# Decoder-layer kernel: reordered per-head projection jobs, earlier query-key products, and a per-chunk table for the next head's projection fill

A Trainium2 kernel in raw Bass, reviewed for correctness before it was run.

## The reference

~~~python
import numpy as np
import jax
import jax.numpy as jnp
def _softmax(x, axis=-1):
    return jax.nn.softmax(x, axis=axis)
def _gelu(x):
    return jax.nn.gelu(x, approximate=True)
def _silu(x):
    return jax.nn.silu(x)
def _sigmoid(x):
    return jax.nn.sigmoid(x)
def _layernorm(x, axis=-1, eps=1e-05):
    m = jnp.mean(x, axis=axis, keepdims=True)
    v = jnp.var(x, axis=axis, keepdims=True)
    return (x - m) / jnp.sqrt(v + eps)
def _scatter_add(tgt, idx, src, axis=0):
    return tgt.at[idx].add(src)
def _segment_sum(src, seg, n):
    return jax.ops.segment_sum(src, seg, n)
kernel_name = 'mk_decoder_preln_d1_seqx_r4_e5970c'
def setup_inputs(seed: int=0):
    np.random.seed(seed)
    _w = jnp.asarray
    def _rec_inputs():
        import jax
        import jax.numpy as jnp
        _rk = jax.random.key(seed)
        x = 7.22e-05 + 1 * jax.random.normal(jax.random.fold_in(_rk, 1), (4, 512, 512), jnp.float32)
        _lenS = 512 - jax.random.randint(jax.random.fold_in(_rk, 7), (4,), 0, max(1, 512 // 4) + 1, jnp.int32)
        _lenS2 = 512 - jax.random.randint(jax.random.fold_in(_rk, 8), (4,), 0, max(1, 512 // 4) + 1, jnp.int32)
        _ctx_1024P = jax.random.normal(jax.random.fold_in(_rk, 11), (4, 16, 256), jnp.float32)
        _ctx_1024c = jax.random.dirichlet(jax.random.fold_in(_rk, 511), 0.3 * jnp.ones((16,), jnp.float32), (4, 512))
        _ctx_1024t = jnp.einsum('bsk,bkd->bsd', _ctx_1024c, _ctx_1024P)
        _ctx_1024t = _ctx_1024t * jax.lax.rsqrt(jnp.mean(jnp.square(_ctx_1024t)) + 1e-12) * 0.953939
        ctx_1024 = 2.81802e-05 + 1.00001 * (_ctx_1024t + 0.3 * jax.random.normal(jax.random.fold_in(_rk, 611), (4, 512, 256), jnp.float32))
        return (x, ctx_1024)
    x, ctx_1024 = _rec_inputs()
    def _L0_attn_setup():
        import jax, jax.numpy as jnp
        import numpy as np
        B, L, IDIM = (1, 256, 512)
        H, DK, DV, K = (16, 128, 128, 4)
        KEY_DIM = H * DK
        VAL_DIM = H * DV
        CONV_DIM = 2 * KEY_DIM + VAL_DIM
        EPS = 1e-06
        def _l2norm(t):
            return t * jax.lax.rsqrt(jnp.sum(t * t, axis=-1, keepdims=True) + EPS)
        key = jax.random.key(seed)
        ks = jax.random.split(key, 8)
        s = 0.02
        x = jax.random.normal(ks[0], (B, L, IDIM), jnp.float32)
        Wqkv = jax.random.normal(ks[1], (IDIM, CONV_DIM), jnp.float32) * s
        Wz = jax.random.normal(ks[2], (IDIM, VAL_DIM), jnp.float32) * s
        Wb = jax.random.normal(ks[3], (IDIM, H), jnp.float32) * s
        Wa = jax.random.normal(ks[4], (IDIM, H), jnp.float32) * s
        conv_w = jax.random.normal(ks[5], (CONV_DIM, 1, K), jnp.float32) * 0.2
        A_log = jnp.log(jax.random.uniform(ks[6], (H,), jnp.float32, 0.1, 16.0))
        dt_bias = jnp.ones((H,), jnp.float32)
        norm_w = jnp.ones((DV,), jnp.float32)
        Wout = jax.random.normal(ks[7], (VAL_DIM, IDIM), jnp.float32) * s
        return dict(x=x, Wqkv=Wqkv, Wz=Wz, Wb=Wb, Wa=Wa, conv_w=conv_w, A_log=A_log, dt_bias=dt_bias, norm_w=norm_w, Wout=Wout)
    _L0_attn_all = _L0_attn_setup()
    _L0_attn_in = {k: v for k, v in _L0_attn_all.items() if k in ('Wqkv', 'Wz', 'Wb', 'Wa', 'conv_w', 'A_log', 'dt_bias', 'norm_w', 'Wout')}
    del _L0_attn_all
    def _L0_xattn_setup():
        import jax, jax.numpy as jnp
        import numpy as np
        key = jax.random.key(seed)
        ks = jax.random.split(key, 6)
        B, L, N, C, D = (8, 128, 512, 256, 128)
        return {'teacher_logits': jax.random.normal(ks[0], (B, L, N), dtype=jnp.float32), 'teacher_features': jax.random.normal(ks[1], (B, N, C), dtype=jnp.float32), 'Wq': jax.random.normal(ks[2], (D, C), dtype=jnp.float32) * (1.0 / np.sqrt(C)), 'bq': jnp.zeros((D,), dtype=jnp.float32), 'Wk': jax.random.normal(ks[3], (D, C), dtype=jnp.float32) * (1.0 / np.sqrt(C)), 'bk': jnp.zeros((D,), dtype=jnp.float32)}
    _L0_xattn_all = _L0_xattn_setup()
    _L0_xattn_in = {k: v for k, v in _L0_xattn_all.items() if k in ('Wq', 'bq', 'Wk', 'bk')}
    del _L0_xattn_all
    def _L0_ffn_setup():
        import jax, jax.numpy as jnp
        import numpy as np
        B, S, D, R, E = (4, 512, 512, 64, 8)
        SCALING = 64.0 / 16.0
        key = jax.random.key(seed)
        k1, k2, k3, k4 = jax.random.split(key, 4)
        x = jax.random.normal(k1, (B, S, D), dtype=jnp.float32)
        A = jax.random.normal(k2, (E, R, D), dtype=jnp.float32) * 0.02
        Bw = jax.random.normal(k3, (E, D, R), dtype=jnp.float32) * 0.02
        Wg = jax.random.normal(k4, (E, D), dtype=jnp.float32) * 0.02
        return {'x': x, 'A': A, 'Bw': Bw, 'Wg': Wg}
    _L0_ffn_all = _L0_ffn_setup()
    _L0_ffn_in = {k: v for k, v in _L0_ffn_all.items() if k in ('A', 'Bw', 'Wg')}
    del _L0_ffn_all
    return {'x': x, 'ctx_1024': ctx_1024, 'L0_attn_Wqkv': _L0_attn_in['Wqkv'], 'L0_attn_Wz': _L0_attn_in['Wz'], 'L0_attn_Wb': _L0_attn_in['Wb'], 'L0_attn_Wa': _L0_attn_in['Wa'], 'L0_attn_conv_w': _L0_attn_in['conv_w'], 'L0_attn_A_log': _L0_attn_in['A_log'], 'L0_attn_dt_bias': _L0_attn_in['dt_bias'], 'L0_attn_norm_w': _L0_attn_in['norm_w'], 'L0_attn_Wout': _L0_attn_in['Wout'], 'L0_xattn_Wq': _L0_xattn_in['Wq'], 'L0_xattn_bq': _L0_xattn_in['bq'], 'L0_xattn_Wk': _L0_xattn_in['Wk'], 'L0_xattn_bk': _L0_xattn_in['bk'], 'L0_ffn_A': _L0_ffn_in['A'], 'L0_ffn_Bw': _L0_ffn_in['Bw'], 'L0_ffn_Wg': _L0_ffn_in['Wg']}
def reference(x, ctx_1024, L0_attn_Wqkv, L0_attn_Wz, L0_attn_Wb, L0_attn_Wa, L0_attn_conv_w, L0_attn_A_log, L0_attn_dt_bias, L0_attn_norm_w, L0_attn_Wout, L0_xattn_Wq, L0_xattn_bq, L0_xattn_Wk, L0_xattn_bk, L0_ffn_A, L0_ffn_Bw, L0_ffn_Wg):
    import jax
    import jax.numpy as jnp
    def _L0_attn_ref(x, Wqkv, Wz, Wb, Wa, conv_w, A_log, dt_bias, norm_w, Wout):
        import jax, jax.numpy as jnp
        import numpy as np
        B, L, IDIM = (1, 256, 512)
        H, DK, DV, K = (16, 128, 128, 4)
        KEY_DIM = H * DK
        VAL_DIM = H * DV
        CONV_DIM = 2 * KEY_DIM + VAL_DIM
        EPS = 1e-06
        def _l2norm(t):
            return t * jax.lax.rsqrt(jnp.sum(t * t, axis=-1, keepdims=True) + EPS)
        b, l, _ = x.shape
        qkv = jnp.einsum('bld,dc->blc', x, Wqkv)
        qkv = jnp.transpose(qkv, (0, 2, 1))
        qkv = jax.lax.conv_general_dilated(qkv, conv_w, window_strides=(1,), padding=[(K - 1, 0)], dimension_numbers=('NCL', 'OIL', 'NCL'), feature_group_count=CONV_DIM)
        qkv = jax.nn.silu(jnp.transpose(qkv, (0, 2, 1)))
        q, k, v = jnp.split(qkv, [KEY_DIM, 2 * KEY_DIM], axis=-1)
        z = jnp.einsum('bld,dv->blv', x, Wz)
        beta = jax.nn.sigmoid(jnp.einsum('bld,dh->blh', x, Wb))
        A = -jnp.exp(A_log)
        dt = jax.nn.softplus(jnp.einsum('bld,dh->blh', x, Wa) + dt_bias)
        g = dt * A
        q = _l2norm(q.reshape(b, l, H, DK))
        k = _l2norm(k.reshape(b, l, H, DK))
        v = v.reshape(b, l, H, DV)
        scale = DK ** (-0.5)
        qs = jnp.transpose(q, (1, 0, 2, 3)) * scale
        ks_ = jnp.transpose(k, (1, 0, 2, 3))
        vs = jnp.transpose(v, (1, 0, 2, 3))
        bs = jnp.transpose(beta, (1, 0, 2))
        gs = jnp.transpose(g, (1, 0, 2))
        M0 = jnp.zeros((b, H, DK, DV), jnp.float32)
        def step(M, inp):
            q_t, k_t, v_t, b_t, g_t = inp
            M = M * jnp.exp(g_t)[..., None, None]
            Mk = jnp.einsum('bhd,bhdv->bhv', k_t, M)
            M = M + jnp.einsum('bhd,bhv->bhdv', k_t, (v_t - Mk) * b_t[..., None])
            o_t = jnp.einsum('bhd,bhdv->bhv', q_t, M)
            return (M, o_t)
        _, out = jax.lax.scan(step, M0, (qs, ks_, vs, bs, gs))
        out = jnp.transpose(out, (1, 0, 2, 3))
        zg = z.reshape(b, l, H, DV)
        rms = jax.lax.rsqrt(jnp.mean(out * out, axis=-1, keepdims=True) + EPS)
        out = out * rms * norm_w * jax.nn.silu(zg)
        out = out.reshape(b, l, VAL_DIM)
        return jnp.einsum('blv,vd->bld', out, Wout)
    def _L0_xattn_ref(teacher_logits, teacher_features, Wq, bq, Wk, bk):
        import jax, jax.numpy as jnp
        import numpy as np
        query = jnp.einsum('bnc,dc->bnd', teacher_features, Wq) + bq
        key = jnp.einsum('bnc,dc->bnd', teacher_features, Wk) + bk
        energy = jnp.einsum('bnd,bmd->bnm', query, key)
        attention = jax.nn.softmax(energy, axis=-1)
        x_m = jnp.einsum('bln,bmn->blm', teacher_logits, attention)
        return x_m
    def _L0_ffn_ref(x, A, Bw, Wg):
        import jax, jax.numpy as jnp
        import numpy as np
        B, S, D, R, E = (4, 512, 512, 64, 8)
        SCALING = 64.0 / 16.0
        bsz, seq_len, dim = x.shape
        xf = x.reshape(-1, dim)
        logits = jnp.einsum('nd,ed->ne', xf, Wg)
        prob = jax.nn.softmax(logits, axis=-1)
        gate = jnp.argmax(prob, axis=-1)
        prob_sel = jnp.take_along_axis(prob, gate[:, None], axis=1)
        mask = jax.nn.one_hot(gate, E, dtype=xf.dtype)
        h = jnp.einsum('nd,erd->ner', xf, A)
        h = h * mask[:, :, None]
        y = jnp.einsum('ner,eor->no', h, Bw)
        y = y * SCALING * prob_sel
        return y.reshape(bsz, seq_len, -1)
    x = x + _L0_attn_ref(_layernorm(x, axis=-1), L0_attn_Wqkv, L0_attn_Wz, L0_attn_Wb, L0_attn_Wa, L0_attn_conv_w, L0_attn_A_log, L0_attn_dt_bias, L0_attn_norm_w, L0_attn_Wout)
    x = x + _L0_xattn_ref(_layernorm(x, axis=-1), ctx_1024, L0_xattn_Wq, L0_xattn_bq, L0_xattn_Wk, L0_xattn_bk)
    x = x + _L0_ffn_ref(_layernorm(x, axis=-1), L0_ffn_A, L0_ffn_Bw, L0_ffn_Wg)
    return x
_drawn_inputs = setup_inputs
def setup_inputs(seed=0):
    import zlib
    import numpy as np
    out = dict(_drawn_inputs(seed))
    spreads = {'L0_attn_dt_bias': (1.0, 0.6),
     'L0_attn_norm_w': (1.0, 0.6),
     'L0_xattn_bq': (0.0, 0.1),
     'L0_xattn_bk': (0.0, 0.8)}
    factors = {'L0_attn_Wb': 4.399, 'L0_attn_Wa': 8.0, 'L0_attn_A_log': 8.0}
    for name, (base, spread) in spreads.items():
        noise = np.random.default_rng([zlib.crc32(name.encode()), seed]).standard_normal(out[name].shape)
        drawn = base * np.exp(spread * noise) if base else spread * noise
        out[name] = jnp.asarray(drawn.astype(out[name].dtype))
    for name, factor in factors.items():
        out[name] = (out[name] * factor).astype(out[name].dtype)
    return out
~~~

## The kernel before

This version passed the check below.

Parts that the change does not touch are left out, as marked.

~~~python
import concourse.bass as bass
from concourse import mybir
from concourse.alu_op_type import AluOpType as ALU
F32 = mybir.dt.float32
F32R = mybir.dt.float32r
U32 = mybir.dt.uint32
ACT = mybir.ActivationFunctionType
AX = mybir.AxisListType
P = 128
B, S, D = 4, 512, 512
H = 16
NC = S // P
ND = D // P
N = B * S
E, R = 8, 64
CTX = 256
NCT = CTX // P
TAPS = 4
BLK = 16
PAIR = 2 * BLK
NPAIR = P // PAIR
UNITS = B * NC
SCALING = 4.0
EPS_LN = 1e-5
EPS_L2 = 1e-6
EPS_RMS = 1e-6
MASKED = -30000.0
K_, V_, Q_, Z_ = range(4)
JOBS = [(kind, b) for kind in (K_, V_) for b in range(B)] + [(kind, b) for b in range(B) for kind in (Q_, Z_)]
NJ = len(JOBS)
AHEAD, FIRST = 7, 2
JOB_BANK = [3 if (kind, b) in ((Q_, 1), (Q_, 3)) else job % 2 for job, (kind, b) in enumerate(JOBS)]
FILL_0, FILL = (0, 4, 4, 4), (5, 4, 4, 3)
def conv_index(kind, b):
    return 4 * kind + b
def layer(nc, x, ctxT, w_heads, w_ba, conv_w, a_log, dt_bias, norm_w, w_out, wqT, bq, wkT, bk, aT, bwT, wgT, out):
    base = (nc.sbuf_base + 63) // 64 * 64
    limit = nc.sbuf_usable_end
    place = {}
    def at(offset, name, shape, dtype=F32):
        size = 4
        for n in shape[1:]:
            size *= n
        assert base + offset + size <= limit, (name, offset, size, limit - base)
        place[name] = (offset, offset + size)
        return nc.alloc_sbuf_tensor_at(name, shape, dtype, offset=base + offset)
    class Plan:
        def __init__(self, start):
            self.end = start
        def __call__(self, name, shape, dtype=F32):
            t = at(self.end, name, shape, dtype)
            self.end = (place[name][1] + 31) // 32 * 32
            return t
    sb = Plan(0)
    ident = sb("ident", [P, P])
    ident_r = sb("ident_r", [P, P], F32R)
    tri = sb("tri", [P, P])
    after_r = sb("after_r", [P, P], F32R)
    ones_r = sb("ones_r", [P, P], F32R)
    neg_r = sb("neg_r", [P, P], F32R)
    upper = sb("upper", [P, P])
    normw = sb("normw", [P, 1])
    consts_end = sb.end
# ... lines 64 to 77 left out
    cvec = sb("cvec", [P, B, NC])
    q_sq = sb("q_sq", [P, B, NC])
    q_eps = sb("q_eps", [P, B, NC])
    o_sq = sb("o_sq", [P, NC, B])
    o_ms = sb("o_ms", [P, NC, B])
# ... lines 83 to 184 left out
    blkN_d = nc.dram_tensor("blkN_d", [NPAIR, UNITS, PAIR, PAIR], F32, kind="Internal").ap()
    blkT_d = nc.dram_tensor("blkT_d", [NPAIR, UNITS, PAIR, PAIR], F32, kind="Internal").ap()
    o_d = nc.dram_tensor("o_d", [H, P, B, NC, P], F32, kind="Internal").ap()
    bank = [nc.alloc_psum_tensor(f"bank{i}", [P, S], F32) for i in range(8)]
# ... lines 189 to 197 left out
    def sem(name):
        sems[name] = nc.alloc_semaphore(name)
# ... lines 200 to 250 left out
    SUB = 2 * (BLK - 1)
    MERGES = 2 * NC
    PE_, ACT_, DVE_, POOL_ = range(4)
    with nc.Block() as block:
        @block.sync
        def _(sp):
# ... lines 257 to 277 left out
            sp.wait_ge(blkT_zero, 16)
            def head(h, more):
                sp.wait_ge(nT_done, 4 * h + 4)
                hold(sp, "sp")
# ... lines 282 to 309 left out
                else:
                    sp.wait_ge(proj_done, NJ * H)
                    sp.wait_ge(wlo_done, 4 * H)
                    sp.wait_ge(vtr_done, 4 * H)
# ... lines 314 to 348 left out
            for c in range(NC):
                load_residual(0, c)
            def batch(b, more):
                load_heads(b, 2)
                load_heads(b, 3)
# ... lines 354 to 369 left out
        def _(pe):
# ... lines 371 to 405 left out
            def proj(kind, b, bk, lo=0, hi=3 * ND):
# ... lines 407 to 409 left out
                if hi == 3 * ND:
                    last.then_inc(proj_done, 1)
            def job_waits(h, job):
                kind, b = JOBS[job]
                if b == 0:
# ... lines 415 to 422 left out
                else:
                    pe.wait_ge(conv_done, 12 * of + conv_index(*before) + 1)
            def whole_job(h, job):
                job_waits(h, job)
                proj(*JOBS[job], JOB_BANK[job])
            for job in range(AHEAD):
# ... lines 429 to 443 left out
            def head(h, first, more):
                for c in range(NC):
# ... lines 446 to 454 left out
                    if c == 1:
                        pe.wait_ge(conv_done, 12 * h + conv_index(V_, 2) + 1)
                    read = (0, 0, 2, 1)[c]
                    pe.wait_ge(ksq_done, 4 * h + read)
# ... lines 459 to 475 left out
                    if c == 0:
                        for job in range(AHEAD, 2 * B):
                            whole_job(h, job)
                def q_transpose(b):
                    pe.wait_ge(silu_done, 12 * h + conv_index(Q_, b) + 1)
                    if b:
                        pe.wait_ge(qsq_done, 4 * h + b)
                    else:
                        pe.wait_ge(ktok_done, 4 * h + 4)
# ... lines 485 to 488 left out
                def v_transpose(b):
                    pe.wait_ge(silu_done, 12 * h + conv_index(V_, b) + 1)
                    if b:
                        pe.wait_ge(nv_done, 4 * h + b)
                    else:
                        pe.wait_ge(og_done, 4 * h)
                    for c in range(NC):
                        last = tr(grid(6)[:, c, :], vT[:, b, c, :], ident[:, :])
                    last.then_inc(vtr_done, 1)
                part = [0]
                def ahead(count):
                    if not more:
                        return
                    for m in range(part[0], min(part[0] + count, AHEAD * 3 * ND)):
                        job, n = divmod(m, 3 * ND)
                        if n == 0:
                            job_waits(h + 1, job)
                        proj(*JOBS[job], JOB_BANK[job], n, n + 1)
                    part[0] += count
                def qk(c):
                    if c == 0:
                        pe.wait_ge(silu_done, 12 * h + 12)
                        pe.wait_ge(nT_done, 4 * h + 4)
                    pe.wait_ge(pT_done, 4 * h + max(c - 1, 0))
                    for b in range(B):
                        last = mm(grid(5 + 2 * (c % 2))[:, b, :], kT[:, b, c, :], qT[:, b, c, :], start=True, stop=True)
                    last.then_inc(qk_mm, 1)
                pe.wait_ge(ktok_done, 4 * h + 3)
                pe.wait_ge(ksq_done, 4 * h + 3)
                for job in range(2 * B, NJ):
                    kind, b = JOBS[job]
                    whole_job(h, job)
                    if kind == Z_:
                        v_transpose(b)
                        if b:
                            q_transpose(b - 1)
                ahead(3 * ND)
                q_transpose(B - 1)
                qk(0)
                qk(1)
                ahead((FIRST - 1) * 3 * ND)
                qk(2)
                qk(3)
                def merge_y(n):
                    level, c = divmod(n, NC)
                    if level == 0:
                        pe.wait_ge(x0_done, 4 * h + c + 1)
                        pe.wait_ge(t32_in, 64 * h + 64)
                    else:
                        pe.wait_ge(x1_done, 4 * h + c + 1)
                        pe.wait_ge(t32_done, 4 * h + c + 1)
                    if n == 0:
                        pe.wait_ge(conv_done, 12 * h + 12)
                        pe.wait_ge(gam_done, 4 * h + 4)
                    if n >= 2:
                        pe.wait_ge(y_copied, MERGES * h + n - 1)
                    for b in range(B):
                        x = x1[:, c % 2, b, :] if level else x0[:, (c + 1) % 2, b, :]
                        last = mm(grid(3 + n % 2)[:, b, :], x, t32[:, b, c, :], start=True, stop=True)
                    last.then_inc(y_mrg, 1)
                def merge_z(n):
                    level, c = divmod(n, NC)
                    pe.wait_ge(y_copied, MERGES * h + n + 1)
                    if level == 0:
                        pe.wait_ge(tT_done, 4 * h + c + 1)
                    if n == 0:
                        pe.wait_ge(pT_done, 4 * h + 4)
                    if n >= 2:
                        pe.wait_ge(merged, MERGES * h + n - 1)
                    for b in range(B):
                        last = mm(grid(5 + 2 * (n % 2))[:, b, :], y1[:, n % 2, b, :], tT[:, b, c, :], start=True, stop=True)
                    last.then_inc(z_mrg, 1)
                merge_y(0)
                for n in range(1, MERGES):
                    merge_y(n)
                    merge_z(n - 1)
                merge_z(MERGES - 1)
                for c in range(NC):
                    fill = FILL if c else FILL_0
                    if c == 0:
                        pe.wait_ge(qsq_done, 4 * h + 4)
                        pe.wait_ge(nv_done, 4 * h + 4)
                    else:
                        pe.wait_ge(s_done, 3 * h + c)
                        pe.wait_ge(kg_done, 3 * h + c)
                        for b in range(B):
                            last = mm(grid(2)[:, b, :], kdT[:, b, c - 1, :], state[:, c % 2, b, :], start=True, stop=True)
                        last.then_inc(ks_mm, 1)
                        ahead(fill[0])
                        pe.wait_ge(rhs_done, 3 * h + c)
                    pe.wait_ge(merged, MERGES * h + NC + c + 1)
                    for b in range(B):
                        last = mm(grid(3)[:, b, :], tT[:, b, c, :], nv[:, b, c, :], start=True, stop=True)
                    last.then_inc(w1_mm, 1)
                    ahead(fill[1])
                    pe.wait_ge(w1_done, 4 * h + c + 1)
                    pe.wait_ge(x2_only, 2 * h + 2)
                    for b in range(B):
                        last = mm(grid(2)[:, b, :], nT[:, b, c, :], w1[:, c % 2, b, :], start=True, stop=True)
                    last.then_inc(v_mm, 1)
                    ahead(fill[2])
                    pe.wait_ge(vv_done, 4 * h + c + 1)
                    for b in range(B):
                        last = mm(grid(3)[:, b, :], tT[:, b, c, :], vv[:, b, :], start=True, stop=True)
                    last.then_inc(tv_mm, 1)
                    if c:
                        out_transpose(h, c - 1)
                    ahead(fill[3])
                    pe.wait_ge(w_done, 4 * h + c + 1)
                    if c < 3:
# ... lines 599 to 757 left out
        def _(act):
# ... lines 759 to 773 left out
            with act.Fori(1, B) as b:
                tokens(b)
            def split(h, kind):
                act.wait_ge(raw_in[kind % 2], 32 * h + 16 * (kind // 2) + 16)
                fn(w_hi[:, kind % 2, :, :], w_raw[:, kind % 2, :, :], ACT.Copy).then_inc(whi_done, 1)
# ... lines 779 to 790 left out
            def taps_of(h, kind):
                fn(cw[:, kind, :], cw_all[:, kind, h, :], ACT.Copy).then_inc(cw_ready, 1)
            def tap(h, kind, b):
                job = JOBS.index((kind, b))
                act.wait_ge(proj_done, NJ * h + job + 1)
                fn(dest(kind, b), grid(JOB_BANK[job]), ACT.Copy, scale=cw[:, kind, TAPS - 1:TAPS]).then_inc(tap_done, 1)
            def silu(h, kind, b):
                act.wait_ge(conv_done, 12 * h + conv_index(kind, b) + 1)
                fn(dest(kind, b), dest(kind, b), ACT.Silu).then_inc(silu_done, 1)
# ... lines 800 to 809 left out
            tap(0, V_, 2)
            act.wait_ge(proj_done, 4)
            split(0, Q_)
            def head(h, more):
# ... lines 814 to 818 left out
                for c in range(NC):
# ... lines 820 to 829 left out
                    if c == 2:
                        act.wait_ge(proj_done, NJ * h + 8)
                        split(h, Z_)
                    if c == 1:
                        tap(h, V_, 3)
                def q_squares(b):
                    act.wait_ge(qtr_done, 4 * h + b + 1)
                    if b:
                        act.wait_ge(qsq_done, 4 * h + b)
                    else:
                        act.wait_ge(ksq_done, 4 * h + 4)
                    for c in range(NC):
                        last = fn(vv[:, c, :], grid(2)[:, c, :], ACT.Square, accum_out=q_sq[:, b, c:c + 1])
                    last.then_inc(qsq_done, 1)
                def z_silu(b):
                    job = JOBS.index((Z_, b))
                    act.wait_ge(proj_done, NJ * h + job + 1)
                    if b == 0:
                        act.wait_ge(og_done, 4 * h)
                    fn(zT[:, b, :, :], grid(JOB_BANK[job]), ACT.Silu).then_inc(z_done, 1)
                def merge_blocks(c):
                    act.wait_ge(nT_done, 4 * h + c + 1)
                    if c < 2:
                        act.wait_ge(y_mrg, MERGES * h)
                    else:
                        act.wait_ge(y_mrg, MERGES * h + NC + c - 1)
                    for s in (0, P // 2):
                        rows, cols = slice(s, s + PAIR), slice(s + PAIR, s + 2 * PAIR)
                        last = fn(x1[rows, c % 2, :, cols], nT[rows, :, c, cols], ACT.Copy)
                    last.then_inc(x1_done, 1)
                def rhs0(b):
                    act.wait_ge(vtr_done, 4 * h + b + 1)
                    if b == 0:
                        act.wait_ge(knorm_done, h + 1)
                        act.wait_ge(rhs_done, 3 * h)
                        act.wait_ge(w1_mm, 4 * h)
                    for c in range(NC):
                        last = fn(nv[:, b, c, :], grid(6)[:, c, :], ACT.Copy, scale=k_norm[:, b, c:c + 1])
                    last.then_inc(nv_done, 1)
                tap(h, Q_, 0)
                silu(h, V_, 0)
                silu(h, V_, 1)
                silu(h, V_, 2)
                z_silu(0)
                silu(h, V_, 3)
                silu(h, Q_, 0)
                rhs0(0)
                merge_blocks(0)
                tap(h, Q_, 1)
                merge_blocks(1)
                z_silu(1)
                silu(h, Q_, 1)
                rhs0(1)
                q_squares(0)
                tap(h, Q_, 2)
                z_silu(2)
                silu(h, Q_, 2)
                rhs0(2)
                q_squares(1)
                tap(h, Q_, 3)
                if more:
                    act.wait_ge(proj_done, NJ * h + JOBS.index((Q_, B - 1)) + 1)
                    split(h + 1, K_)
                z_silu(3)
                silu(h, Q_, 3)
                rhs0(3)
                q_squares(2)
                if more:
                    act.wait_ge(proj_done, NJ * h + NJ)
                    split(h + 1, V_)
                q_squares(3)
                if more:
                    for kind in (K_, V_, Q_):
                        taps_of(h + 1, kind)
                    act.wait_ge(cw_ready, 3 * h + 6)
                    act.wait_ge(qk_mm, 4 * h + 4)
                    act.wait_ge(kg_done, 3 * h + 3)
                    act.wait_ge(vtr_done, 4 * h + 4)
                    for b in range(FIRST):
                        tap(h + 1, K_, b)
                def merge_copy(n):
                    act.wait_ge(y_mrg, MERGES * h + n + 1)
                    if n >= 2:
                        act.wait_ge(z_mrg, MERGES * h + n - 1)
                    else:
                        act.wait_ge(blkT_out, 32 * h + 32)
                    fn(y1[:, n % 2, :, :], grid(3 + n % 2), ACT.Copy).then_inc(y_copied, 1)
                for n in range(MERGES):
                    merge_copy(n)
                    if n in (NC, NC + 1):
                        merge_blocks(n - NC + 2)
                for c in range(NC):
                    act.wait_ge(w1_mm, 4 * h + c + 1)
                    if c == 0:
                        act.wait_ge(y_mrg, MERGES * h + NC)
                    if c >= 2:
                        act.wait_ge(o_mm, 4 * h + c - 1)
                    fn(w1[:, c % 2, :, :], grid(3), ACT.Copy).then_inc(w1_done, 1)
                    if more and c == 3:
                        tap(h + 1, V_, 1)
                    act.wait_ge(v_mm, 4 * h + c + 1)
                    if c:
                        act.wait_ge(tv_mm, 4 * h + c)
                    else:
                        act.wait_ge(qsq_done, 4 * h + 4)
                    fn(vv[:, :, :], grid(2), ACT.Copy).then_inc(vv_done, 1)
                    if more:
                        tap(h + 1, *((K_, 2), (K_, 3), (V_, 0), (V_, 2))[c])
                    act.wait_ge(o_mm, 4 * h + c + 1)
                    act.wait_ge(ot_mm, 4 * h + c)
                    for b in range(B):
                        last = fn(o_tmp[:, b, :], grid(4)[:, b, :], ACT.Square, accum_out=o_sq[:, c, b:b + 1])
                    last.then_inc(osq_done, 1)
                    if more:
                        if c == 0:
                            silu(h + 1, K_, 0)
                        if c < 3:
                            silu(h + 1, K_, c + 1)
                        if c == 2:
                            act.wait_ge(proj_done, NJ * h + NJ + 4)
                            split(h + 1, Q_)
                    else:
                        act.wait_ge(wo_in[c], 16)
# ... lines 953 to 970 left out
            o_split(0, 1)
            def batch(b, more):
                def exponentials(m):
                    act.wait_ge(en_neg, 4 * b + m + 1)
# ... lines 975 to 1033 left out
        def _(dve):
            tt, ts, stt, copy = nc.vector.tensor_tensor, nc.vector.tensor_scalar, nc.vector.scalar_tensor_tensor, nc.vector.tensor_copy
            def normalise_x(b):
# ... lines 1037 to 1045 left out
                dve.wait_ge(stat0_step, 2 * NC * b + 2 * NC)
                ts(ve0[:, :], mv0[:, :, 1], EPS_LN, None, ALU.add).then_inc(ve0_done, 1)
                dve.wait_ge(rstd0_done, b + 1)
                dve.wait_ge(xtr_done, NC * b)
                for c in range(NC):
                    ts(x_n[:, c, :], x_in[:, c, :], mv0[:, c, 0:1], rstd0[:, c:c + 1], ALU.subtract, ALU.mult).then_inc(xn_done, 1)
                for c in range(NC):
                    dve.wait_ge(xhi_done, NC * b + c + 1)
# ... lines 1054 to 1059 left out
            tt(wba_lo[:, :, :], wba[:, :, :], wba_hi[:, :, :].bitcast(F32), ALU.subtract).then_inc(wba_split, 1)
            def split(h, kind):
                dve.wait_ge(whi_done, 4 * h + kind + 1)
                tt(w_lo[:, kind % 2, :, :], w_raw[:, kind % 2, :, :], w_hi[:, kind % 2, :, :].bitcast(F32),
# ... lines 1064 to 1089 left out
            chain(tt(sp_l[:, :, :], sp_l[:, :, :], sp_p[:, :, :], ALU.add))
            chain(stt(sp_l[:, :, :], sp_x[:, :, :], 0.0, sp_l[:, :, :], ALU.max, ALU.add))
            chain(tt(sp_l[:, :, :], sp_l[:, :, :], by_unit(alog), ALU.mult))
            chain(ts(sp_l[:, :, :], sp_l[:, :, :], -1.0, -1e30, ALU.mult, ALU.max))
            def by_head(t):
                return t[:, :, :, :].rearrange("p h b c -> p (b c) h")
            chain(copy(by_head(g_hi), sp_l[:, :, :]))
            chain(tt(by_head(g_lo), sp_l[:, :, :], by_head(g_hi).bitcast(F32), ALU.subtract))
            chain(ts(sp_m[:, :, :], sp_m[:, :, :], 1.0, None, ALU.add))
            nc.vector.reciprocal(by_head(beta), sp_m[:, :, :]).then_inc(tokens_ready, 1)
            def dest(kind, b):
                return (kT, vT, qT)[kind][:, b, :, :].rearrange("p c t -> p (c t)")
            def conv(h, kind, b):
                n = conv_index(kind, b)
                d = dest(kind, b)
                for k in range(1, TAPS):
                    if k == 1:
                        dve.wait_ge(tap_done, 12 * h + n + 1)
                    else:
                        dve.wait_ge(conv_step, 24 * h + 2 * n + k - 1)
                    stt(d[:, k:S], bank[JOB_BANK[JOBS.index((kind, b))]][:, 0:S - k], cw[:, kind, TAPS - 1 - k:TAPS - k], d[:, k:S],
                        ALU.mult, ALU.add).then_inc(conv_done if k == TAPS - 1 else conv_step, 1)
            for b in range(B):
                conv(0, K_, b)
            conv(0, V_, 0)
            conv(0, V_, 1)
            conv(0, V_, 2)
            split(0, Q_)
            def normalise(h, c):
                dve.wait_ge(orstd_done, 4 * h + c + 1)
                tt(o_tmp[:, :, :], grid(4), spread(o_rstd[:, c, :]), ALU.mult).then_inc(on_done, 1)
            def gated(h, c):
                dve.wait_ge(ot_mm, 4 * h + c + 1)
                dve.wait_ge(og_out[c % 2], 32 * h + 16 * (c // 2))
                stt(og[:, c % 2, :, :], grid(6), normw[:, :], zT[:, :, c, :], ALU.mult, ALU.mult).then_inc(og_done, 1)
            def head(h, first, more):
                if not first:
                    normalise(h - 1, NC - 1)
                for c in range(NC):
                    dve.wait_ge(ksq_done, 4 * h + c + 1)
                    if c == 0:
                        dve.wait_ge(s_mm, 3 * h)
                    ts(k_sqe[:, :, c], k_sq[:, :, c], EPS_L2, None, ALU.add).then_inc(kvec_step, 1)
                    dve.wait_ge(kvec_step, 8 * h + 2 * c + 1)
                    nc.vector.reciprocal(k_inv[:, :, c], k_sqe[:, :, c]).then_inc(kvec_step, 1)
                    dve.wait_ge(kvec_step, 8 * h + 2 * c + 2)
                    dve.wait_ge(head_vecs, 3 * h + 3)
                    tt(cvec[:, :, c], k_inv[:, :, c], beta_h[:, :, c], ALU.mult).then_inc(cvec_done, 1)
                    copy(k_tok[:, :, c, :], grid(ktr_bank(c))).then_inc(ktok_done, 1)
                    if c == 1:
                        conv(h, V_, 3)
                    dve.wait_ge(gram_mm, 4 * h + c + 1)
                    dve.wait_ge(lc_done, 4 * h + c + 1)
                    tt(nT[:, :, c, :], grid(5 + 2 * (c % 2)), pT[:, :, c, :], ALU.mult).then_inc(nT_done, 1)
                    if c == 1 and not first:
                        gated(h - 1, NC - 1)
                split(h, Z_)
                conv(h, Q_, 0)
                conv(h, Q_, 1)
                conv(h, Q_, 2)
                if more:
                    split(h + 1, K_)
                conv(h, Q_, 3)
                dve.wait_ge(qsq_done, 4 * h + 4)
                ts(q_eps[:, :, :], q_sq[:, :, :], EPS_L2, EPS_RMS * P, ALU.add, ALU.mult).then_inc(qeps_done, 1)
                def probabilities(c):
                    dve.wait_ge(qk_mm, 4 * h + c + 1)
                    if c == 0:
                        dve.wait_ge(ke_done, 3 * h + 3)
                        dve.wait_ge(nT_done, 4 * h + 4)
                    tt(pT[:, :, c, :], grid(5 + 2 * (c % 2)), pT[:, :, c, :], ALU.mult).then_inc(pT_done, 1)
                for c in range(NC):
                    probabilities(c)
                if more:
                    split(h + 1, V_)
                dve.wait_ge(t32_in, 64 * h + 64)
                for c in range(NC):
                    nc.vector.transpose(tT[:, :, c, :], t32[:, :, c, :]).then_inc(tT_done, 1)
                if more:
                    for b in range(FIRST):
                        conv(h + 1, K_, b)
                for n in range(MERGES):
                    level, c = divmod(n, NC)
                    dve.wait_ge(z_mrg, MERGES * h + n + 1)
                    tt(tT[:, :, c, :], tT[:, :, c, :], grid(5 + 2 * (n % 2)), ALU.subtract).then_inc(merged, 1)
                    if level == 0:
                        dve.wait_ge(merged, MERGES * h + n + 1)
                        nc.vector.transpose(t32[:, :, c, :], tT[:, :, c, :]).then_inc(t32_done, 1)
                def mean_square(c):
                    dve.wait_ge(osq_done, 4 * h + c + 1)
                    stt(o_ms[:, c, :], o_sq[:, c, :], 1.0 / P, q_eps[:, :, c], ALU.mult, ALU.add).then_inc(oms_done, 1)
                for c in range(NC):
                    if c:
                        dve.wait_ge(ks_mm, 3 * h + c)
                        tt(nv[:, :, c, :], nv[:, :, c, :], grid(2), ALU.subtract).then_inc(rhs_done, 1)
                        mean_square(c - 1)
                        if more and c == 3:
                            conv(h + 1, V_, 1)
                        normalise(h, c - 1)
                    dve.wait_ge(tv_mm, 4 * h + c + 1)
                    tt(w1[:, c % 2, :, :], w1[:, c % 2, :, :], grid(3), ALU.subtract).then_inc(w_done, 1)
                    if c:
                        gated(h, c - 1)
                    if c < 3:
                        dve.wait_ge(s_mm, 3 * h + c + 1)
                        new = state[:, (c + 1) % 2, :, :]
                        if c == 0:
                            copy(new, grid(5)).then_inc(s_done, 1)
                        else:
                            dve.wait_ge(sg_done, 2 * h + c)
                            tt(new, new, grid(5), ALU.add).then_inc(s_done, 1)
                    if more:
                        conv(h + 1, *((K_, 2), (K_, 3), (V_, 0), (V_, 2))[c])
                    else:
                        dve.wait_ge(wo_hi_done, c + 1)
# ... lines 1205 to 1207 left out
                mean_square(NC - 1)
                if more:
                    split(h + 1, Q_)
            head(0, True, True)
            with dve.Fori(1, H - 1) as h:
# ... lines 1213 to 1223 left out
            o_split(0, 1)
            def batch(b, more):
                def maximum(m):
                    dve.wait_ge(en_mm, 4 * b + m + 1)
                    nc.vector.reduce_max(a_max[:, m:m + 1], bank[6 + m % 2][:, :], AX.X).then_inc(en_max, 1)
                    dve.wait_ge(en_max, 4 * b + m + 1)
                    ts(a_neg[:, m:m + 1], a_max[:, m:m + 1], -1.0, None, ALU.mult).then_inc(en_neg, 1)
                def attention(m):
                    dve.wait_ge(en_exp, 4 * b + m + 1)
                    nc.vector.reciprocal(a_inv[:, m:m + 1], a_sum[:, m:m + 1]).then_inc(en_inv, 1)
                    dve.wait_ge(en_inv, 4 * b + m + 1)
                    ts(att[:, m, :], att[:, m, :], a_inv[:, m:m + 1], None, ALU.mult).then_inc(att_done, 1)
                def residual(stage, c):
                    n = 4 * stage + c
                    dve.wait_ge((oproj_mm, xm_mm)[stage], 4 * b + c + 1)
                    if stage == 0:
                        dve.wait_ge(res_in[c], 16 * b + 16)
                    tt(x_res[:, c, :], x_res[:, c, :], bank[c % 2][:, :], ALU.add).then_inc((x1r_done, x2_done)[stage], 1)
                    dve.wait_ge((x1r_done, x2_done)[stage], 4 * b + c + 1)
                    nc.vector.bn_stats(stats[:, stage, c, :], x_res[:, c, :]).then_inc(ln_step, 1)
# ... lines 1244 to 1246 left out
                    dve.wait_ge(ln_step, 16 * b + 2 * n + 2)
                    ts(ve[:, stage, c:c + 1], mv[:, stage, c, 1:2], EPS_LN, None, ALU.add).then_inc(ln_ve, 1)
                def layernorm(stage, c):
                    n = 4 * stage + c
# ... lines 1251 to 1255 left out
                    ts(xl[:, c % 2, :], x_res[:, c, :], mv[:, stage, c, 0:1], rstd[:, stage, c:c + 1],
                       ALU.subtract, ALU.mult).then_inc(ln_done, 1)
                maximum(0)
                maximum(1)
# ... lines 1260 to 1282 left out
                def route(c):
# ... lines 1284 to 1287 left out
                    dve.wait_ge(rt_step, s + 1)
                    ts(lg_neg[:, c:c + 1], lg_max[:, c, 0:1], -1.0, None, ALU.mult).then_inc(rt_neg, 1)
                    dve.wait_ge(rt_exp, 4 * b + c + 1)
                    nc.vector.reciprocal(ex_inv[:, c:c + 1], ex_sum[:, c:c + 1]).then_inc(rt_step, 1)
                    nc.vector.max(ex_max[:, c, :], ex[:, c, :]).then_inc(rt_step, 1)
                    dve.wait_ge(rt_step, s + 3)
                    ts(ex_scale[:, c:c + 1], ex_max[:, c, 0:1], ex_inv[:, c:c + 1], SCALING, ALU.mult, ALU.mult).then_inc(rt_step, 1)
                    nc.vector.max_index(ex_idx[:, c, :], ex_max[:, c, :], ex[:, c, :]).then_inc(rt_step, 1)
                    dve.wait_ge(rt_step, s + 5)
                    copy(ex_idxf[:, c:c + 1], ex_idx[:, c, 0:1]).then_inc(rt_step, 1)
                    dve.wait_ge(rt_step, s + 6)
                    ts(gate[:, c, :], expert[:, :], ex_idxf[:, c:c + 1], ex_scale[:, c:c + 1], ALU.is_equal, ALU.mult).then_inc(gate_done, 1)
                    dve.wait_ge(gate_done, 4 * b + c + 1)
                    dve.wait_ge(h_mm, 4 * b + c + 1)
                    dve.wait_ge(hmT_mm, 4 * b + max(c - 1, 0))
                    tt(hm[:, c % 2, :].rearrange("p (e r) -> p e r", e=E), bank[c % 2][:, :].rearrange("p (e r) -> p e r", e=E),
                       gate[:, c, :].unsqueeze(2).to_broadcast([P, E, R]), ALU.mult).then_inc(hm_done, 1)
                def result(c):
                    dve.wait_ge(y_mm, 4 * b + c + 1)
                    dve.wait_ge(y_store[c % 2], 32 * b + 16 * (c // 2))
                    tt(y_out[:, c % 2, :], x_res[:, c, :], bank[4 + c % 2][:, :], ALU.add).then_inc(y_done, 1)
                dve.wait_ge(t_expert, 2)
                route(0)
# ... lines 1311 to 1322 left out
        def _(pool):
            tt, memset = nc.gpsimd.tensor_tensor, nc.gpsimd.memset
            step = [0]
            def chain(ins):
                step[0] += 1
                ins.then_inc(consts_set, 1)
                pool.wait_ge(consts_set, step[0])
            def triangle(out, op, fill, kept, multiplier, col):
                chain(memset(out, kept))
                chain(nc.gpsimd.affine_select(out=out, in_=out, compare_op=op, fill=fill, base=0,
# ... lines 1333 to 1373 left out
            decays(0, 1)
            def head(h, more):
                def scaled(c):
                    pool.wait_ge(decay_done, 4 * h + c + 1)
                    pool.wait_ge(cvec_done, 4 * h + c + 1)
                    tt(pT[:, :, c, :], pT[:, :, c, :], spread(cvec[:, :, c]), ALU.mult).then_inc(lc_done, 1)
                def scaled_k(c):
                    pool.wait_ge(lc_done, 4 * h + c + 1)
                    pool.wait_ge(ktok_done, 4 * h + c + 1)
                    tt(k_tok[:, :, c, :], k_tok[:, :, c, :], spread(pT[:, :, c, P - 1]), ALU.mult).then_inc(ke_done, 1)
                pool.wait_ge(o_mm, 4 * h)
                pool.wait_ge(gt_done, 4 * h + 2)
# ... lines 1386 to 1400 left out
                def merge_blocks(c):
# ... lines 1402 to 1406 left out
                    tt(x0[:, (c + 1) % 2, :, :], nT[:, :, c, :], upper[:, :].unsqueeze(1).to_broadcast([P, B, P]),
                       ALU.mult).then_inc(x0_done, 1)
                merge_blocks(0)
                pool.wait_ge(inv_set, 2 * h + 2)
                pool.wait_ge(blkN_in, 32 * h + 32)
                for j in range(BLK - 1):
# ... lines 1413 to 1416 left out
                    tt(products, blkN[:, j, j + 1:BLK].unsqueeze(2).to_broadcast([P, below, j + 1]),
                       blkT[:, j, 0:j + 1].unsqueeze(1).to_broadcast([P, below, j + 1]), ALU.mult).then_inc(sub_step, 1)
                    pool.wait_ge(sub_step, done + 1)
                    rows = blkT[:, j + 1:BLK, 0:j + 1]
                    tt(rows, rows, products, ALU.subtract).then_inc(sub_step, 1)
                pool.wait_ge(gam_done, 4 * h + 4)
                for c in range(1, NC):
                    tt(kdT[:, :, c - 1, :], kT[:, :, c, :], gam[:, :, c, :], ALU.mult).then_inc(kg_done, 1)
                for c in range(1, NC):
                    merge_blocks(c)
                pool.wait_ge(qk_mm, 4 * h + 4)
                pool.wait_ge(qtr_done, 4 * h + 4)
                for c in range(1, NC):
                    tt(qT[:, :, c, :], qT[:, :, c, :], gam[:, :, c, :], ALU.mult).then_inc(qg_done, 1)
                pool.wait_ge(x1_done, 4 * h + 4)
                pool.wait_ge(x0_done, 4 * h + 4)
# ... lines 1433 to 1443 left out
                for c in (1, 2):
                    pool.wait_ge(s_done, 3 * h + c)
                    pool.wait_ge(o_mm, 4 * h + c)
                    tt(state[:, (c + 1) % 2, :, :], state[:, c % 2, :, :], spread(gam[:, :, c, P - 1]), ALU.mult).then_inc(sg_done, 1)
                    deviation(c - 1)
                if more:
# ... lines 1450 to 1474 left out
_ORDER = ["x", "ctxT", "w_heads", "w_ba", "conv_w", "a_log", "dt_bias", "norm_w", "w_out", "wqT", "bq", "wkT", "bk", "aT", "bwT", "wgT"]
def kernel(**inputs):
# ... lines 1477 to 1511 left out
    for name in _ORDER:
        v = np.ascontiguousarray(laid[name])
        arrays[f"in_{name}"] = v
        args.append(nc.dram_tensor(f"in_{name}", v.shape, my.dt.from_np(v.dtype), kind="ExternalInput").ap())
    out = nc.dram_tensor("out_dram", (B, NC, P, D), my.dt.from_np(np.dtype(f)), kind="ExternalOutput").ap()
# ... lines 1517 to 1520 left out
~~~

## The change

The change reschedules the gated delta-rule attention loop so that the query projections finish sooner. The four `qk` products can then run on the tensor engine before the last Z projection, and the scalar and vector engines are reordered to match. The weight split for Z moves into the Gram loop, and the split for the next head's V moves behind the first K convolution. The matmuls of the next head's first seven jobs are redistributed over the chunk recurrence with a separate fill row for each chunk, so that more of them sit where the tensor engine would otherwise wait.

~~~diff
--- before.py
+++ after.py
@@ -25,13 +25,14 @@
 EPS_L2 = 1e-6
 EPS_RMS = 1e-6
 MASKED = -30000.0
 K_, V_, Q_, Z_ = range(4)
-JOBS = [(kind, b) for kind in (K_, V_) for b in range(B)] + [(kind, b) for b in range(B) for kind in (Q_, Z_)]
+JOBS = [(kind, b) for kind in (K_, V_) for b in range(B)] + [
+    (Q_, 0), (Z_, 0), (Q_, 1), (Q_, 2), (Z_, 1), (Q_, 3), (Z_, 2), (Z_, 3)]
 NJ = len(JOBS)
 AHEAD, FIRST = 7, 2
-JOB_BANK = [3 if (kind, b) in ((Q_, 1), (Q_, 3)) else job % 2 for job, (kind, b) in enumerate(JOBS)]
-FILL_0, FILL = (0, 4, 4, 4), (5, 4, 4, 3)
+JOB_BANK = [{Q_: (0, 3, 0, 3)[b], Z_: 1}.get(kind, job % 2) for job, (kind, b) in enumerate(JOBS)]
+FILL = ((0, 4, 4, 4), (9, 4, 4, 3), (6, 4, 4, 3), (5, 3, 2, 1))
 def conv_index(kind, b):
     return 4 * kind + b
 def layer(nc, x, ctxT, w_heads, w_ba, conv_w, a_log, dt_bias, norm_w, w_out, wqT, bq, wkT, bk, aT, bwT, wgT, out):
     base = (nc.sbuf_base + 63) // 64 * 64
@@ -521,15 +522,14 @@
                     if kind == Z_:
                         v_transpose(b)
                         if b:
                             q_transpose(b - 1)
+                        if b == B - 2:
+                            for c in range(NC):
+                                qk(c)
                 ahead(3 * ND)
                 q_transpose(B - 1)
-                qk(0)
-                qk(1)
                 ahead((FIRST - 1) * 3 * ND)
-                qk(2)
-                qk(3)
                 def merge_y(n):
                     level, c = divmod(n, NC)
                     if level == 0:
                         pe.wait_ge(x0_done, 4 * h + c + 1)
@@ -563,9 +563,9 @@
                     merge_y(n)
                     merge_z(n - 1)
                 merge_z(MERGES - 1)
                 for c in range(NC):
-                    fill = FILL if c else FILL_0
+                    fill = FILL[c]
                     if c == 0:
                         pe.wait_ge(qsq_done, 4 * h + 4)
                         pe.wait_ge(nv_done, 4 * h + 4)
                     else:
@@ -873,41 +873,41 @@
                 z_silu(0)
                 silu(h, V_, 3)
                 silu(h, Q_, 0)
                 rhs0(0)
+                tap(h, Q_, 1)
                 merge_blocks(0)
-                tap(h, Q_, 1)
                 merge_blocks(1)
+                tap(h, Q_, 2)
+                silu(h, Q_, 1)
                 z_silu(1)
-                silu(h, Q_, 1)
                 rhs0(1)
                 q_squares(0)
-                tap(h, Q_, 2)
-                z_silu(2)
                 silu(h, Q_, 2)
-                rhs0(2)
-                q_squares(1)
                 tap(h, Q_, 3)
                 if more:
                     act.wait_ge(proj_done, NJ * h + JOBS.index((Q_, B - 1)) + 1)
                     split(h + 1, K_)
+                z_silu(2)
+                rhs0(2)
+                q_squares(1)
+                silu(h, Q_, 3)
                 z_silu(3)
-                silu(h, Q_, 3)
                 rhs0(3)
                 q_squares(2)
-                if more:
-                    act.wait_ge(proj_done, NJ * h + NJ)
-                    split(h + 1, V_)
-                q_squares(3)
                 if more:
                     for kind in (K_, V_, Q_):
                         taps_of(h + 1, kind)
                     act.wait_ge(cw_ready, 3 * h + 6)
                     act.wait_ge(qk_mm, 4 * h + 4)
                     act.wait_ge(kg_done, 3 * h + 3)
                     act.wait_ge(vtr_done, 4 * h + 4)
-                    for b in range(FIRST):
-                        tap(h + 1, K_, b)
+                    tap(h + 1, K_, 0)
+                    act.wait_ge(proj_done, NJ * h + NJ)
+                    split(h + 1, V_)
+                q_squares(3)
+                if more:
+                    tap(h + 1, K_, 1)
                 def merge_copy(n):
                     act.wait_ge(y_mrg, MERGES * h + n + 1)
                     if n >= 2:
                         act.wait_ge(z_mrg, MERGES * h + n - 1)
@@ -1137,38 +1137,38 @@
                     tt(cvec[:, :, c], k_inv[:, :, c], beta_h[:, :, c], ALU.mult).then_inc(cvec_done, 1)
                     copy(k_tok[:, :, c, :], grid(ktr_bank(c))).then_inc(ktok_done, 1)
                     if c == 1:
                         conv(h, V_, 3)
+                    if c == 3:
+                        split(h, Z_)
                     dve.wait_ge(gram_mm, 4 * h + c + 1)
                     dve.wait_ge(lc_done, 4 * h + c + 1)
                     tt(nT[:, :, c, :], grid(5 + 2 * (c % 2)), pT[:, :, c, :], ALU.mult).then_inc(nT_done, 1)
                     if c == 1 and not first:
                         gated(h - 1, NC - 1)
-                split(h, Z_)
                 conv(h, Q_, 0)
                 conv(h, Q_, 1)
                 conv(h, Q_, 2)
                 if more:
                     split(h + 1, K_)
                 conv(h, Q_, 3)
-                dve.wait_ge(qsq_done, 4 * h + 4)
-                ts(q_eps[:, :, :], q_sq[:, :, :], EPS_L2, EPS_RMS * P, ALU.add, ALU.mult).then_inc(qeps_done, 1)
                 def probabilities(c):
                     dve.wait_ge(qk_mm, 4 * h + c + 1)
                     if c == 0:
                         dve.wait_ge(ke_done, 3 * h + 3)
                         dve.wait_ge(nT_done, 4 * h + 4)
                     tt(pT[:, :, c, :], grid(5 + 2 * (c % 2)), pT[:, :, c, :], ALU.mult).then_inc(pT_done, 1)
                 for c in range(NC):
                     probabilities(c)
-                if more:
-                    split(h + 1, V_)
                 dve.wait_ge(t32_in, 64 * h + 64)
                 for c in range(NC):
                     nc.vector.transpose(tT[:, :, c, :], t32[:, :, c, :]).then_inc(tT_done, 1)
                 if more:
-                    for b in range(FIRST):
-                        conv(h + 1, K_, b)
+                    conv(h + 1, K_, 0)
+                    split(h + 1, V_)
+                    conv(h + 1, K_, 1)
+                dve.wait_ge(qsq_done, 4 * h + 4)
+                ts(q_eps[:, :, :], q_sq[:, :, :], EPS_L2, EPS_RMS * P, ALU.add, ALU.mult).then_inc(qeps_done, 1)
                 for n in range(MERGES):
                     level, c = divmod(n, NC)
                     dve.wait_ge(z_mrg, MERGES * h + n + 1)
                     tt(tT[:, :, c, :], tT[:, :, c, :], grid(5 + 2 * (n % 2)), ALU.subtract).then_inc(merged, 1)
~~~

## The check

The check is the build for the chip, then a run in the instruction-level simulator with its race detector on. The run must end, and the outputs must be finite and agree with the reference within bounds. The ways it can end:

A. it passes
B. a data race: two accesses to the same memory (SBUF, PSUM or DRAM) that nothing orders, a PSUM bank conflict among them
C. a semaphore race: a wait that different increments can meet, or an increment or clear that is not ordered with a wait and can change what the wait sees
D. deadlock or hang: instructions wait on each other for ever, whether the build finds the cycle, the simulator stops, or the run times out
E. NaN or inf turns up in an output or on the way
F. wrong values: finite, but they differ from the reference by more than the check allows
G. a read of memory that was never written or still holds another tile's data, or an access out of bounds
H. the build refuses the kernel: no space, an operand or instruction that the hardware rules do not allow, or a check of the builder such as low-precision accumulation
I. the chip stops the program with an error

## The review, before the run

**Job order and banks.** Jobs 8 to 15 are now Q0, Z0, Q1, Q2, Z1, Q3, Z2, Z3. Z stays on bank 1, and Q uses banks 0, 3, 0, 3. K and V keep `job % 2`. The `proj_done` targets of the taps, of `z_silu` and of `split(h + 1, K_)` are taken from `JOBS.index`, so they follow the new order. `split(h + 1, K_)` waits for Q3 (now job 13), and `split(h + 1, V_)` waits for all 16 jobs.

**Counted semaphores.** Taps, convs, silus and `z_silu` still run in index order, so `tap_done`, `conv_done`, `silu_done` and `z_done` keep their meaning.

**Middle of the head.**
- `qk` after Z2 needs `silu_done` 12h+12 and `pT_done`. ACT reaches `silu(h, Q_, 3)` without needing Z3.
- DVE reaches `probabilities` without the old `qsq_done` wait, which now comes later.
- `z_silu(3)`, `rhs0(3)`, `q_squares(2)`, `tap(h + 1, K_, 0)` and `q_squares(3)` each wait on PE work that precedes them. No cycle here.

**Early `split(h, Z_)` on DVE at c = 3.** ACT makes `whi_done` 4h+4 at its c = 2, before the `ksq_done` that DVE has just awaited. Safe.

**`taps_of` before `q_squares(3)`.** `silu(h, Q_, 3)` has already waited for `conv_done` 12h+12, so the old `cw` is no longer read. Safe.

**`split(h + 1, V_)` behind `t32_in` on DVE.** This is safe unless SP loads the next Z weights before `t32`. Those lines are not shown.

**Fill table.** The total is right: 12 + 12 before the chunks, then 12 + 20 + 17 + 11, which makes 84 = `AHEAD * 3 * ND`. What matters is where each job starts, because `if n == 0: job_waits(h + 1, job)` blocks PE until the conv of the bank's previous job has finished.

- c = 0 covers m = 24–35, which is K2. It needs conv K0, done before the merges.
- c = 1 covers m = 36–55. K3 starts at 36 and needs conv K1, which is done. V0 starts at 48 and needs conv K2, which DVE runs at the end of its c = 0. Fine.
- c = 2 covers m = 56–72. V1 starts at 60, in `fill[0]`, and needs conv K3. DVE runs that after its c = 1 `s_done`, with no further need of PE. Fine.
- c = 2, `fill[3]`: the earlier slots bring `part` to 56 + 6 + 4 + 4 = 70, so this call issues m = 70, 71 and 72. m = 72 is job 6, n = 0: V2 on bank 0. The last job there is job 4, V0, so PE waits for `conv_done` ≥ 12(h+1) + 5.

DVE runs `conv(h + 1, V_, 0)` as the last step of its c = 2 trip, after `dve.wait_ge(s_mm, 3 * h + c + 1)`, which is 3h+3. The third `s_mm` of the head is the state product of chunk 2. It needs the corrected `w1`, so PE issues it after `pe.wait_ge(w_done, 4 * h + c + 1)`, and that line comes after `ahead(fill[3])`.

PE therefore waits for conv V0, DVE waits for `s_mm`, and `s_mm` sits behind PE's own wait. ACT cannot help. It can do `tap(h + 1, V_, 0)`, but it then waits for chunk 2's `o_mm`, which needs the same stalled PE.

With the old rows, c = 2 ended at part = 68. m = 72 then fell in `fill[0]` of c = 3, behind `pe.wait_ge(s_done, 3 * h + c)`, which was safe. The new row reaches one matmul too far. This already happens in head 0, where `more` is true.

Dropping the bank wait would not be a fix, since V2 would then overwrite bank 0 while conv V0 still reads it.

**Least trusted place:** the third row of `FILL`, `(6, 4, 4, 3)`.

**Numerics, shapes and space:** the arithmetic and the buffers are unchanged.

A 3%, B 2%, C 1%, D 91%, E 0.5%, F 1%, G 0.5%, H 0.5%, I 0.5%

Forecast: D

## The result

The version deadlocked.

~~~text
DeadlockException: Deadlock detected!
simulate(): machine quiescent with 9 timeline(s) still parked — deadlock:
  core 0 I-1363: parked on DeviceAcquire { device: Engine { engine: PE, component: WAIT_STAGE }, role: OTHER, parts: DeviceParts { mask: 65535, mode: 0 } }
  core 0 I-1363: parked on SemWait { wait: SyncWait { sync_type: semaphore, id: 131, ant_name: Some("conv_done"), wait_mode: sem_ge_imm, wait_value: Some(17), wait_reg: None }, receive_overhead_ns: 29 }
  core 0 I-1365: parked on DeviceAcquire { device: Engine { engine: PE, component: WAIT_STAGE }, role: OTHER, parts: DeviceParts { mask: 65535, mode: 0 } }
  core 0 I-261: parked on SemWait { wait: SyncWait { sync_type: semaphore, id: 192, ant_name: Some("og_done"), wait_mode: sem_ge_imm, wait_value: Some(3), wait_reg: None }, receive_overhead_ns: 0 }
  core 0 I-3907: parked on SemWait { wait: SyncWait { sync_type: semaphore, id: 186, ant_name: Some("o_mm"), wait_mode: sem_ge_imm, wait_value: Some(3), wait_reg: None }, receive_overhead_ns: 4 }
  core 0 I-5262: parked on SemWait { wait: SyncWait { sync_type: semaphore, id: 184, ant_name: Some("s_mm"), wait_mode: sem_ge_imm, wait_value: Some(3), wait_reg: None }, receive_overhead_ns: 11 }
  core 0 I-6893: parked on SemWait { wait: SyncWait { sync_type: semaphore, id: 188, ant_name: Some("oms_done"), wait_mode: sem_ge_imm, wait_value: Some(3), wait_reg: None }, receive_overhead_ns: 35 }
  core 0 I-6895: parked on DeviceAcquire { device: Engine { engine: Pool, component: WAIT_STAGE }, role: OTHER, parts: DeviceParts { mask: 65535, mode: 0 } }
  core 0 I-6897: parked on DeviceAcquire { device: Engine { engine: Pool, component: WAIT_STAGE }, role: OTHER, parts: DeviceParts { mask: 65535, mode: 0 } }
  Core 0: DVE waits for PE, PE waits for DVE.
  The program has branches, so an instruction said to be still to come may never run.
  Core 0: DVE is stuck at I-5262 (EventSemaphore, just before kernel.py:1200): s_mm (Sem184) is 2 and must be >= 3. PE I-1369 (Matmult, kernel.py:601) would add 1, but comes 5 instructions after I-1363, where PE is stuck; 6 more instructions would add to it.
  Core 0: PE is stuck at I-1363 (Matmult, kernel.py:409): conv_done (Sem131) is 16 and must be >= 17. DVE I-5269 (TensorScalarPtr, kernel.py:1110) would add 1, but comes 4 instructions after I-5262, where DVE is stuck; 19 more instructions would add to it.
[cut]
~~~

## The repair

A later version passed the same check. Against the failing version:

~~~diff
--- before.py
+++ after.py
@@ -25,19 +25,19 @@
 EPS_L2 = 1e-6
 EPS_RMS = 1e-6
 MASKED = -30000.0
 K_, V_, Q_, Z_ = range(4)
 JOBS = [(kind, b) for kind in (K_, V_) for b in range(B)] + [
     (Q_, 0), (Z_, 0), (Q_, 1), (Q_, 2), (Z_, 1), (Q_, 3), (Z_, 2), (Z_, 3)]
 NJ = len(JOBS)
 AHEAD, FIRST = 7, 2
 JOB_BANK = [{Q_: (0, 3, 0, 3)[b], Z_: 1}.get(kind, job % 2) for job, (kind, b) in enumerate(JOBS)]
-FILL = ((0, 4, 4, 4), (9, 4, 4, 3), (6, 4, 4, 3), (5, 3, 2, 1))
+FILL = ((0, 4, 4, 4), (5, 4, 4, 3), (5, 4, 4, 3), (5, 4, 4, 3))
 def conv_index(kind, b):
     return 4 * kind + b
 def layer(nc, x, ctxT, w_heads, w_ba, conv_w, a_log, dt_bias, norm_w, w_out, wqT, bq, wkT, bk, aT, bwT, wgT, out):
     base = (nc.sbuf_base + 63) // 64 * 64
     limit = nc.sbuf_usable_end
     place = {}
     def at(offset, name, shape, dtype=F32):
         size = 4
         for n in shape[1:]:
~~~

## Why

**The fault** lies in the new table `FILL = ((0, 4, 4, 4), (9, 4, 4, 3), (6, 4, 4, 3), (5, 3, 2, 1))`. It decides at which point of the chunk loop PE issues 60 of the 84 projection matmuls (`AHEAD * 3 * ND`) of the next head's first seven jobs; the other 24 are issued before the loop.

**The count on PE.** `ahead(3 * ND)` and `ahead((FIRST - 1) * 3 * ND)` issue 24 matmuls before the chunks. Chunk 0 adds 12, since `fill[0]` is used only for c > 0, so `part` is 36. Chunk 1 adds 20 and reaches 56.

In chunk 2 the first three slots add 14 and reach 70. Then `ahead(fill[3])` issues m = 70, 71 and 72. `divmod(72, 12)` is job 6, n = 0, the first matmul of V2 on bank 0. `job_waits(h + 1, job)` makes it wait until the conv of job 4 (V0) has read the same bank: `pe.wait_ge(conv_done, 12 * of + conv_index(*before) + 1)`. For the head after head 0 that is 12 + 4 + 1 = 17. The tool shows `conv_done` at 16 with 17 needed.

**Code order on PE, chunk 2.** `ahead(fill[3])` comes first, then `pe.wait_ge(w_done, 4 * h + c + 1)`, then the state product that raises `s_mm`. The tool places that `s_mm` increment 5 instructions after I-1363, where PE is stuck.

**Code order on DVE, trip c = 2.** `dve.wait_ge(s_mm, 3 * h + c + 1)` comes first, for the value 3. The state update follows, and only then `conv(h + 1, *((K_, 2), (K_, 3), (V_, 0), (V_, 2))[c])`, which is V0 and would raise `conv_done` to 17. The tool reports `s_mm` at 2 with 3 needed, and the `conv_done` increment 4 instructions later.

So PE waits for a conv that DVE performs after its `s_mm` wait, and DVE waits for a product that PE issues after its conv wait. The value `o_mm` ≥ 3 matches ACT's wait in the same chunk. The waits on `og_done` and `oms_done` are consistent with other engines stalled behind the cycle.

**The two rows act together.** With row 1 at (9, 4, 4, 3) and row 2 at (5, 4, 4, 3), chunk 2 would end at 72. With rows (5, 4, 4, 3) and (6, 4, 4, 3) it would end at 69. In both, m = 72 would fall in chunk 3. Only the pair reaches 73.

**The repair** changes nothing but `FILL`. Every row after the first becomes (5, 4, 4, 3), which are the counts before the change. Chunk 2 now ends at 36 + 16 + 16 = 68, and m = 72 is the last of the five in chunk 3's `fill[0]`. That slot stands behind `pe.wait_ge(s_done, 3 * h + c)`. By then PE has issued chunk 2's state product, and DVE has passed its `s_mm` wait and goes straight to conv V0. The tap for V0 also needs nothing further from PE. The cycle is gone, and the bank wait stays in force, so this is a cure.

The later version passes with the new job order, the new banks, the earlier `qk` calls and the reordered splits unchanged. They are not the cause. The first and last rows of the table did not cause the deadlock either.

A smaller repair would move one matmul from row 2 to row 3, giving (5, 4, 4, 3) and (6, 3, 2, 1), so that chunk 2 ends at exactly 72. It keeps the 9 of row 1. Not run.

**Not settled:** the condition in `job_waits` is left out, so the use of its `else` branch for job 6 is read from the value 17. How far the fuller rows could go without a stall was not measured.

## On a chip

It would hang a chip too: each engine runs its own in-order stream, and the two semaphore waits can never both be met. The Trainium skill's "TensorE: Matmul & The Clock Gate" says matmuls stay in program order and only weight loads are pulled ahead, so PE could not issue the later state product first. "Debugging Trainium Hangs" lists an unsatisfiable set of semaphore waits as a cause of hangs.

## The review in hindsight

The review was right in letter and in cause. The deciding step was to count `part` slot by slot and ask where each job begins, since only `n == 0` waits: "m = 72 is job 6, n = 0: V2 on bank 0". It then derived `conv_done` ≥ 12(h+1) + 5, which is 17, and `s_mm` ≥ 3h+3, which is 3. The tool reports both values.

It also closed the neighbouring boundaries at m = 36, 48 and 60 before settling on 72, and cleared the reordered jobs and splits, except that it left `split(h + 1, V_)` open on SP lines that are not shown. The repaired version passes with those parts unchanged.

The blame is incomplete: "The new row reaches one matmul too far" and "the third row of `FILL`". The third row alone would end chunk 2 at 69. It takes the 9 of the second row as well to reach 73, which a second count with one old row put back would have shown.

## What to carry to other kernels

When filler work is moved between the steps of a recurrence, count the running total and mark every point where a filler job takes a buffer and so waits. At each such point, list what the releasing engine must first receive from the waiting engine, and check that it has already been issued. One unit past a job boundary can turn free filler into a blocking wait. Count all rows of a schedule table together, because two changes that are harmless alone can cross a boundary as a pair.
